# A change to a kernel

A Trainium2 kernel in raw Bass. Each change is traced through the code before it is run; then its result is given, and at the end why.

## The inputs

The reference program's inputs, by name, type and shape:

~~~text
L0_attn_X: float32 [8, 512, 128]
L0_attn_W_KQV: float32 [384, 128]
L0_attn_W_O: float32 [128, 128]
L0_ffn_norm_scale: float32 [128]
L0_ffn_gate_w: float32 [128, 8]
L0_ffn_gate_b: float32 [8]
L0_ffn_mlp1_w: float32 [8, 128, 512]
L0_ffn_mlp1_b: float32 [8, 512]
L0_ffn_mlp2_w: float32 [8, 256, 128]
L0_ffn_mlp2_b: float32 [8, 128]
~~~

## The kernel

This version passes the check below. Parts that the changes do not touch are left out, as marked.

~~~python
from contextlib import ExitStack
import numpy as np
import concourse.bass as bass
from concourse import mybir
F32 = mybir.dt.float32
BF16 = mybir.dt.bfloat16
I32 = mybir.dt.int32
U32 = mybir.dt.uint32
ALU = mybir.AluOpType
ACT = mybir.ActivationFunctionType
AX = mybir.AxisListType
P = 128
B, S, D = 8, 512, 128
H, DH = 16, 8
E, I = 8, 256
NQ = S // P
NT = B * NQ
HG = 4
NG = H // HG
HALF = H // 2
VC = 16
LIMIT, ALPHA, EPS, THETA = 7.0, 1.702, 1e-5, 10000.0
MASKED = -1e30
K_PART = (0, 0, 0, 1, 1, 2)
Q_PART = (0, 1, 2, 0, 1, 0)
MROW = 96
PT_AT = (0, 640, 1024, 512)
PT_COLS = 1280
UNITS = 5
STEPS = UNITS * H // 2
W1_AT, W2_AT, B2_AT, B1_AT = 0, 2 * I, 2 * I + 2 * D, 2 * I + 2 * D + D // 2
W_COLS = B1_AT + 8
GLU_B, LIN_LO, LIN_HI, LIN_B = (B1_AT + 2 * n for n in range(4))
NF = (B * S * 2) // P + E
XBUF, FBUF, WBUF = 3, 3, 3
MASKED_BY_PE = (0, 6, 7)
SELECTS = 3
def every_512(head):
    return bass.AP(tensor=head.tensor, offset=head.offset, ap=[head.ap[0], [512, 3], [1, P]])
def timeline():
    at = {i: [[] for _ in range(STEPS)] for i in range(-2, B + 2)}
    def put(i, k, name, which):
        at[i + k // STEPS][k % STEPS].append((name, which))
    for b in range(B):
        i = b - 2
# ... lines 46 to 58 left out
            put(b - 1, k + 2, "mout", (b, f))
            put(b - 1, k + 4, "min", (b, f))
        put(b, 5, "xv", b)
        put(b, 7, "V", b)
        for j in range(H // 2):
            if b not in MASKED_BY_PE:
                put(b, 5 * j + 5, "sel", (b, j))
        for g in range(NG):
            for kt in range(NQ):
                put(b, 10 * g + 12 + kt, "pv", (b, g, kt))
            put(b, 10 * g + 16, "oc", (b, g))
            put(b, 10 * g + 18, "OT", (b, g))
        put(b, 50, "AT", b)
        put(b, 52, "WO", b)
    put(-2, 5, "logits", 0)
    put(-2, 6, "rank", 0)
    put(-2, 6, "route", 0)
    put(-2, 8, "wload", 0)
    put(-2, 13, "rowt", 0)
    put(-2, 14, "e2", 0)
    put(-2, 15, "weigh", 0)
    put(-2, 20, "bias", 0)
    put(-1, 30, "bload", 0)
    for n in range(2 * NT):
        put(-1 if n < SCATTER_FIRST else 0, n if n < SCATTER_FIRST else (n - SCATTER_FIRST), "scatter", n)
    for n in range(NF + 2):
        i, k = 1 + n // SLOTS, (n % SLOTS) * STEPS // SLOTS
        if n < NF:
            put(i, k - 3, "xload", n)
            put(i, k - 1, "wcopy", n)
            put(i, k + 2, "H", n)
            put(i, k + 3, "tanh", n)
            put(i, k + 4, "glu", n)
        put(i, k, "F", n)
        if n >= 2:
            put(i, k + 1, "yout", n)
    for c in range(B):
        i, k = (6, 10 * c) if c < 4 else (7, 9 * (c - 4))
        for r in range(2 * NQ):
            put(i, k + r, "gather", (c, r))
        put(i, k + 8, "cload", c)
        for m, d in enumerate((9, 10, 11, 12, 14)):
            put(i, k + d, "mix", (c, m))
        put(i, k + 13, "mtanh", c)
        late = (8 - i) * STEPS + 13 if c == B - 1 else k + 8
        put(i, late, "sload", c)
        late = late + 1 if c == B - 1 else k + 15
        put(i, late, "mix", (c, 5))
        put(i, late + 1, "mix", (c, 6))
        put(i, late + 2, "out", c)
    return at
SLOTS = 15
SCATTER_FIRST = 28
TIMELINE = timeline()
RING = ("Q", "V", "F", "H", "OT", "mT", "AT", "WO")
MIX = 7
def ordinals():
    nth, count, ring = {}, {}, []
    for i, steps in TIMELINE.items():
        for step in steps:
            for name, which in step:
                count[name] = count.get(name, 0) + 1
                nth[name, which] = count[name]
                if name in RING:
                    ring.append((name, which))
    return nth, ring
NTH, RING_USERS = ordinals()
RING_AT = {user: n for n, user in enumerate(RING_USERS)}
def steps():
    for i, ks in TIMELINE.items():
        for k, events in enumerate(ks):
            yield i, k, events
def atleast(eng, sem, n):
    if n > 0:
        eng.wait_ge(sem, n)
def build(nc, x_h, wq_h, wv_h, wo_h, cos_h, sin_h, scale_h, gate_w_h, gate_b_h, w1_h, b1_h, w2_h, b2_h, out_h):
    ctx = ExitStack()
    with ctx:
        def sb(name, shape, dt=F32):
            return ctx.enter_context(nc.sbuf_tensor(name, shape, dt))
        def sem(name):
            return ctx.enter_context(nc.semaphore(name))
        weights = sb("weights", [P, E, W_COLS])
        chosen = sb("chosen", [P, WBUF, W_COLS])
        w1, b1 = weights[:, :, W1_AT:W1_AT + 2 * I], weights[:, :, B1_AT:B1_AT + 4]
        b2 = weights[:, :, B2_AT:B1_AT].bitcast(BF16)
# ... lines 145 to 158 left out
        slot = sb("slot", [P, FBUF, 2 * P])
        glu, lin, tanh_g = (sb(n, [P, 2, I]) for n in ("glu", "lin", "tanh_g"))
        hid = lin
        rowmax = sb("rowmax", [P, NQ, H])
        msplit = sb("msplit", [P, 2, NQ, 3, HALF], BF16)
# ... lines 164 to 179 left out
        bank = ctx.enter_context(nc.psum_tensor("bank", [P, 8, 512], F32))
        ST_BANK, S_BANK, PV_BANK, RING_BANK = (0, 1), (2, 3), 4, (5, 6, 7)
        LOGIT_BANK, RANK_BANK = S_BANK
        X_AT, Y_AT = slice(0, P), slice(P, 2 * P)
        NE = NT * E
        lg, oh1, oh2, sc1, sc2, posb = (t[:, n, :] for t in (glu, lin, tanh_g) for n in range(2))
        tot, inc, cmpj = (actsT[:, 0:NE], actsT[:, NE:2 * NE], acts[:, 0:NE])
        cbf = acts[:, NE:NE + NE // 2].bitcast(BF16)
        small = chosen[:, 0, :]
        desc, jot, onef, v1, v2, nte, cn, e2, p1, idf = (small[:, NT * n:NT * (n + 1)] for n in range(10))
        desc = desc[:, 0:E]
        tio = small[:, NT * 10:NT * 10 + NF]
        ecmp = chosen[:, 1, 0:NF * E]
        esum, start8 = o_sb[:, 0:NF], o_sb[:, P:P + E]
        xnT = probs[:, 0, :, :].rearrange("p a b -> p (a b)")
        zero = probs[:, 1, 0:2, :].rearrange("p a b -> p (a b)")[:, 0:NF * D // 4]
        def cbuf(n):
            return xall[:, NQ * n:NQ * (n + 1), :]
        y_in = [[cbuf(0), cbuf(1)], [cbuf(2), cbuf(3)]]
        x_c, xn_c, s_c, t_c = cbuf(4), cbuf(5), cbuf(6), cbuf(7)
        def dram(name, shape, dt=F32):
            return nc.dram_tensor(name, shape, dt).ap()
        xnT_d = dram("xnT_d", (P, B * S))
        xn_d = dram("xn_d", (B * S, D))
        s_d = dram("s_d", (B * S, D))
        sorted_d = dram("sorted_d", (NF * P, D))
        y_d = dram("y_d", (NF * P, D))
        parts_d = dram("parts_d", (2, 2, 3, DH, H * S), BF16)
        m_d = dram("m_d", (2, 3, HALF * S), BF16)
        b2_d = dram("b2_d", (3, E * D), BF16)
        small_in, big_in = sem("small_in"), sem("big_in")
        ident_made, consts_made, stacks_made = sem("ident_made"), sem("consts_made"), sem("stacks_made")
        zeroed, zero_rows, xn_out, xnT_out, bias_out, bias_in = (sem(n) for n in (
            "zeroed", "zero_rows", "xn_out", "xnT_out", "bias_out", "bias_in"))
        scattered, routed, rows_scaled, weights_made, weights_chosen = (sem(n) for n in (
            "scattered", "routed", "rows_scaled", "weights_made", "weights_chosen"))
        x_in = [sem(f"x_in{n}") for n in range(B)]
        r_dve, sq_done, xnT_copied, e2_done = sem("r_dve"), sem("sq_done"), sem("xnT_copied"), sem("e2_done")
        xnT_ready, logits_ready, ranks_ready = sem("xnT_ready"), sem("logits_ready"), sem("ranks_ready")
        rows_ready = sem("rows_ready")
        st_ready, exp_done, s_ready, max_done = (sem(n) for n in ("st_ready", "exp_done", "s_ready", "max_done"))
        selected, pv_done, o_copied, acts_done = (sem(n) for n in ("selected", "pv_done", "o_copied", "acts_done"))
        recip_done, pv_zeroed = sem("recip_done"), sem("pv_zeroed")
        split_done, m_written = sem("split_done"), [sem(f"m_written{n}") for n in range(2)]
        m_in = [sem(f"m_in{n}") for n in range(2)]
        stack_in = [[sem(f"stack{par}_in{half}") for half in range(2)] for par in range(2)]
        xq_in, xv_in = sem("xq_in"), sem("xv_in")
        roped, qk_sum, hi_done, rest_done, mid_done, low_done, parts_out = (sem(n) for n in (
            "roped", "qk_sum", "hi_done", "rest_done", "mid_done", "low_done", "parts_out"))
        ready = {n: sem(f"{n}_ready") for n in RING}
        mT_copied, v_copied, aT_copied, s_copied, s_out = (sem(n) for n in (
            "mT_copied", "v_copied", "aT_copied", "s_copied", "s_out"))
        xs_in = [sem(f"xs_in{n}") for n in range(XBUF)]
        y_out = [sem(f"y_out{n}") for n in range(FBUF)]
        slot_copied, halves_read, tanh_done, prod_done, hid_done = (sem(n) for n in (
            "slot_copied", "halves_read", "tanh_done", "prod_done", "hid_done"))
        c_in, s_in, mix_step, mix_tanh, out_done = (sem(n) for n in ("c_in", "s_in", "mix_step", "mix_tanh", "out_done"))
        gathered = [sem("gathered0"), sem("gathered1")]
        reader = {"Q": (roped, 1), "V": (v_copied, 1), "F": (slot_copied, 1), "H": (halves_read, 2),
                  "OT": (acts_done, 1), "mT": (mT_copied, 1), "AT": (aT_copied, 1), "WO": (s_copied, 1)}
        def ring_bank(user):
            return bank[:, RING_BANK[RING_AT[user] % 3], :]
        def st_units(b, k):
            return b * STEPS + k + 1
        block = ctx.enter_context(nc.Block())
        @block.sync
        def _(sp):
            x_rows = x_h.rearrange("(b t p) d -> b p t d", p=P, t=NQ)
            xn_rows = xn_d.rearrange("(b t p) d -> b p t d", p=P, t=NQ)
            s_rows = s_d.rearrange("(b t p) d -> b p t d", p=P, t=NQ)
            out_rows = out_h.rearrange("(b t p) d -> b p t d", p=P, t=NQ)
            for b in range(B):
                sp.dma_start(xall[:, NQ * b:NQ * (b + 1), :], x_rows[b]).then_inc(x_in[b], 16)
            for dst, src in ((wq[:, :], wq_h), (scale[:, :], scale_h), (gate[:, :], gate_w_h), (cos[:, :], cos_h),
                             (sin[:, :], sin_h),
                             (gate_b[:, :], gate_b_h.partition_broadcast(P).rearrange("p a e -> p (a e)")),
                             (wv[:, :], wv_h), (wo[:, :], wo_h), (b1, b1_h.rearrange("p (e n) -> p e n", e=E)), (b2_raw[:, :], b2_h)):
                sp.dma_start(dst, src).then_inc(small_in, 16)
            for b in range(B):
                sp.wait_ge(rows_ready, NQ * (b + 1))
                sp.dma_start(xn_rows[b], xall[:, NQ * b:NQ * (b + 1), :]).then_inc(xn_out, 16)
            for b in range(B):
                sp.wait_ge(xnT_copied, b + 1)
                sp.dma_start(xnT_d[:, b * S:(b + 1) * S], xnT[:, b * S:(b + 1) * S]).then_inc(xnT_out, 16)
            sp.wait_ge(zeroed, 1)
            z_d = sorted_d.rearrange("(p q r) d -> q p (r d)", p=P, q=4)
            for q in range(4):
                sp.dma_start(z_d[q], zero).then_inc(zero_rows, 16)
            for i, k, events in steps():
                for name, a in events:
# ... lines 270 to 277 left out
                    elif name == "mout":
                        b, f = a
                        sp.wait_ge(mT_copied, NTH["mT", a])
                        atleast(sp, m_in[f], 16 * b)
                        sp.dma_start(m_d[f].rearrange("c (h q) -> (c h) q", h=HALF), mT[:, f, :]).then_inc(m_written[f], 16)
                    elif name == "min":
# ... lines 284 to 288 left out
                    elif name == "parts":
                        sp.wait_ge(low_done, NTH["low", a])
                        for half in range(2):
                            atleast(sp, stack_in[a % 2][half], STACK_LOADS * 16 * (a // 2))
                        sp.dma_start(parts_d[a % 2].rearrange("a c d (h q) -> (d h) (a c) q", h=H),
                                     parts[:, :, :, :].rearrange("p a c q -> p (a c) q")).then_inc(parts_out, 16)
# ... lines 295 to 318 left out
                    elif name == "xload":
                        if a == 0:
                            sp.wait_ge(scattered, 16 * 2 * NT)
                        atleast(sp, ready["F"], a - XBUF + 1)
                        sp.dma_start(xs[:, a % XBUF, :], sorted_d[a * P:(a + 1) * P, :]).then_inc(xs_in[a % XBUF], 16)
                    elif name == "yout":
                        sp.wait_ge(slot_copied, a + 1)
                        sp.dma_start(y_d[(a - 2) * P:(a - 1) * P, :], slot[:, a % FBUF, Y_AT]).then_inc(y_out[a % FBUF], 16)
                    elif name == "WO":
                        sp.wait_ge(s_copied, a + 1)
                        sp.dma_start(s_rows[a], s_sb[:, :].rearrange("p (t d) -> p t d", t=NQ)).then_inc(s_out, 16)
                    elif name == "cload":
                        atleast(sp, mix_step, MIX * a)
                        sp.dma_start(x_c, x_rows[a]).then_inc(c_in, 16)
                        sp.dma_start(xn_c, xn_rows[a]).then_inc(c_in, 16)
                    elif name == "sload":
                        atleast(sp, mix_step, MIX * a)
                        sp.wait_ge(s_out, 16 * (a + 1))
                        sp.dma_start(s_c, s_rows[a]).then_inc(s_in, 16)
# ... lines 338 to 342 left out
            for s in range(FBUF):
                sp.wait_ge(y_out[s], 16 * NF // FBUF)
        @block.gpsimd
        def _(pool):
            n_made = [0]
            def made(ins):
                n_made[0] += 1
                ins.then_inc(consts_made, 1)
                return n_made[0]
            nc.gpsimd.memset(ident[:, :], 0.0).then_inc(ident_made, 1)
            pool.wait_ge(ident_made, 1)
            nc.gpsimd.affine_select(out=ident[:, :], in_=ident[:, :], compare_op=ALU.not_equal, fill=1.0,
                                    base=0, pattern=[[-1, P]], channel_multiplier=1).then_inc(ident_made, 1)
            nc.gpsimd.memset(zero, 0.0).then_inc(zeroed, 1)
            made(nc.gpsimd.memset(mask2[:, :, :], 0.0))
            made(nc.gpsimd.memset(ltri[:, :], 1.0))
            made(nc.gpsimd.memset(onesb[:, :], 1.0))
            b = made(nc.gpsimd.memset(ones3[:, :], 0.0))
            pool.wait_ge(consts_made, b)
            b = made(nc.gpsimd.memset(ones3[0:3, :], 1.0))
            pool.wait_ge(consts_made, b)
            made(nc.gpsimd.affine_select(out=mask2[:, :, :], in_=mask2[:, :, :], compare_op=ALU.is_ge, fill=MASKED,
                                         base=0, pattern=[[0, 2], [-1, P]], channel_multiplier=1))
            made(nc.gpsimd.affine_select(out=ltri[:, :], in_=ltri[:, :], compare_op=ALU.is_gt, fill=0.0,
                                         base=0, pattern=[[1, P]], channel_multiplier=-1))
            pool.wait_ge(ident_made, 2)
            made(nc.gpsimd.tensor_copy(identb[:, :], ident[:, :]))
            made(nc.gpsimd.iota(desc, pattern=[[-1, E]], base=E, channel_multiplier=0, allow_small_or_imprecise_dtypes=True))
            made(nc.gpsimd.iota(jot, pattern=[[P, NT]], base=0, channel_multiplier=0, allow_small_or_imprecise_dtypes=True))
            made(nc.gpsimd.iota(tio, pattern=[[1, NF]], base=0, channel_multiplier=0, allow_small_or_imprecise_dtypes=True))
            made(nc.gpsimd.memset(onef, 1.0))
            assert n_made[0] == CONSTS
            for n, t in enumerate(ks + qs):
                nc.gpsimd.memset(t[:, :, :].bitcast(F32), 0.0).then_inc(stacks_made, 1)
            nc.gpsimd.memset(vs[:, :, :, :], 0.0).then_inc(stacks_made, 1)
            nc.gpsimd.memset(weights[:, :, B2_AT:B1_AT], 0.0).then_inc(stacks_made, 1)
            pool.wait_ge(stacks_made, 6)
            for t in ks:
                nc.gpsimd.memset(t[MROW:P, :, :], 1.0).then_inc(stacks_made, 1)
            pool.wait_ge(stacks_made, 8)
            nc.gpsimd.memset(vs[:, :, :, DH:DH + 1], 1.0).then_inc(stacks_made, 1)
            assert STACK_SETS == 9
            for i, k, events in steps():
                for name, a in events:
                    if name == "sel":
                        b, j = a
                        pool.wait_ge(exp_done, st_units(b, UNITS * (j + 1) - 1))
                        h0 = 2 * j % HG
                        heads = probs[:, j // 2 % 2, h0:h0 + 2, :]
                        for blk in (every_512(heads[:, 0, :]), every_512(heads[:, 1, :]), heads[:, :, PT_AT[1]:PT_AT[1] + P]):
                            nc.gpsimd.affine_select(out=blk, in_=blk, compare_op=ALU.is_ge, fill=0.0, base=0,
                                                    pattern=[[0, blk.shape[1]], [1, P]],
                                                    channel_multiplier=-1).then_inc(selected, 1)
                    elif name == "sum":
                        pool.wait_ge(roped, NTH["Q", (a, 3)])
                        nc.gpsimd.tensor_tensor(qk[:, :, :], qk[:, :, :], qk_sin[:, :, :], ALU.add).then_inc(qk_sum, 1)
                    elif name == "rest":
                        pool.wait_ge(hi_done, NTH["hi", a])
                        nc.gpsimd.tensor_tensor(qk[:, :, :], qk[:, :, :], parts[:, :, 0, :], ALU.subtract).then_inc(rest_done, 1)
                    elif name == "low":
                        pool.wait_ge(mid_done, NTH["mid", a])
                        nc.gpsimd.tensor_tensor(parts[:, :, 2, :], qk[:, :, :], parts[:, :, 1, :], ALU.subtract).then_inc(low_done, 1)
                    elif name == "scatter":
                        if a == 0:
                            pool.wait_ge(routed, 1)
                            pool.wait_ge(rows_scaled, NT)
                            pool.wait_ge(zero_rows, 64)
                        s, t = a % 2, a // 2
                        nc.gpsimd.indirect_dma_start(
                            out=sorted_d, out_offset=bass.IndirectOffsetOnAxis(ap=index[:, s, t:t + 1], axis=0),
                            in_=xall[:, t, :], in_offset=None).then_inc(scattered, 16)
                    elif name == "gather":
                        c, r = a
                        if c == 0 and r == 0:
                            pool.wait_ge(scattered, 16 * 2 * NT)
                            for s in range(FBUF):
                                pool.wait_ge(y_out[s], 16 * NF // FBUF)
                        if r == 0 and c >= 2:
                            pool.wait_ge(mix_step, MIX * (c - 1))
                        s, t = r // NQ, r % NQ
                        nc.gpsimd.indirect_dma_start(
                            out=y_in[c % 2][s][:, t, :], out_offset=None, in_=y_d,
                            in_offset=bass.IndirectOffsetOnAxis(ap=index[:, s, NQ * c + t:NQ * c + t + 1], axis=0)
                            ).then_inc(gathered[c % 2], 16)
        @block.scalar
        def _(act):
            act.wait_ge(r_dve, R_VAR)
            nc.scalar.activation(sq[:, :], va[:, :], ACT.Sqrt).then_inc(sq_done, 1)
            for b in range(B):
                act.wait_ge(xnT_ready, b + 1)
                nc.scalar.copy(xnT[:, b * S:(b + 1) * S], bank[:, b % 4, :]).then_inc(xnT_copied, 1)
                if b == 3:
                    act.wait_ge(r_dve, R_MS)
                    nc.scalar.activation(sq[:, :], va[:, :], ACT.Sqrt).then_inc(sq_done, 1)
            def exponentials(b, k):
# ... lines 438 to 454 left out
            for i, k, events in steps():
                if 0 <= i < B:
                    exponentials(i, k)
                for name, a in events:
                    if name == "oc":
                        b, g = a
                        act.wait_ge(pv_done, NTH["pv", (b, g, NQ - 1)])
                        atleast(act, ready["OT"], NTH["oc", a] - 1)
                        nc.scalar.copy(o_sb[:, :], bank[:, PV_BANK, :]).then_inc(o_copied, 1)
                    elif name == "V":
# ... lines 465 to 471 left out
                    elif name == "mT":
                        b, f = a
                        act.wait_ge(ready["mT"], NTH["mT", a])
                        atleast(act, m_written[f], 16 * b)
                        nc.scalar.copy(mT[:, f, :], ring_bank((name, a))[0:3 * HALF, 0:256].bitcast(BF16)).then_inc(mT_copied, 1)
                    elif name == "hi":
                        act.wait_ge(qk_sum, NTH["sum", a])
                        atleast(act, parts_out, 16 * a)
                        nc.scalar.copy(parts[:, :, 0, :], qk[:, :, :]).then_inc(hi_done, 1)
                    elif name == "mid":
                        act.wait_ge(rest_done, NTH["rest", a])
                        nc.scalar.copy(parts[:, :, 1, :], qk[:, :, :]).then_inc(mid_done, 1)
                    elif name == "e2":
                        act.wait_ge(r_dve, R_TOP)
                        nc.scalar.activation(e2, e2, ACT.Exp).then_inc(e2_done, 1)
                    elif name == "AT":
                        act.wait_ge(ready["AT"], NTH["AT", a])
                        atleast(act, ready["WO"], a)
                        nc.scalar.copy(actsT[:, :], ring_bank((name, a))).then_inc(aT_copied, 1)
                    elif name == "WO":
                        act.wait_ge(ready["WO"], NTH["WO", a])
                        nc.scalar.copy(s_sb[:, :], ring_bank((name, a))).then_inc(s_copied, 1)
                    elif name == "wcopy":
                        if a == 0:
                            act.wait_ge(routed, 1)
                            act.wait_ge(weights_made, 1)
                            act.wait_ge(bias_in, 16)
                        atleast(act, ready["F"], a)
                        e = act.value_load(expert[0:1, a:a + 1], min_val=0, max_val=E - 1)
                        src = weights[:, :, :].rearrange("p e n -> p (e n)")[:, bass.ds(e * W_COLS, W_COLS)]
                        nc.scalar.copy(chosen[:, a % WBUF, :], src).then_inc(weights_chosen, 1)
                    elif name == "F":
                        act.wait_ge(ready["F"], a + 1)
                        if a - FBUF >= 2:
                            act.wait_ge(y_out[a % FBUF], 16 * youts(a - FBUF))
                        cols = slot_columns(a)
                        nc.scalar.copy(slot[:, a % FBUF, cols], ring_bank((name, a))[:, cols]).then_inc(slot_copied, 1)
                    elif name == "tanh":
                        act.wait_ge(halves_read, 2 * a + 1)
                        atleast(act, prod_done, a - 1)
                        nc.scalar.activation(tanh_g[:, a % 2, :], glu[:, a % 2, :], ACT.Tanh, scale=ALPHA / 2).then_inc(tanh_done, 1)
                    elif name == "mtanh":
                        act.wait_ge(mix_step, MIX * a + 4)
                        nc.scalar.activation(y_in[a % 2][1], y_in[a % 2][0], ACT.Tanh, scale=0.5).then_inc(mix_tanh, 1)
        @block.vector
        def _(dve):
            n_r = [0]
            def link(ins):
                n_r[0] += 1
                ins.then_inc(r_dve, 1)
                dve.wait_ge(r_dve, n_r[0])
            v = nc.vector
            for t in range(NT):
                if t % NQ == 0:
                    dve.wait_ge(x_in[t // NQ], 16)
                ins = v.bn_stats(stats[:, t, :], xall[:, t, :])
            link(ins)
            for t in range(NT):
                ins = v.bn_aggr(mv[:, t, :], stats[:, t, :])
            link(ins)
            link(v.tensor_scalar(va[:, :], mv[:, :, 1], EPS, None, ALU.add))
            assert n_r[0] == R_VAR
            def rsqrt(dst, n_act):
                dve.wait_ge(sq_done, n_act)
                link(v.reciprocal(dst, sq[:, :]))
                link(v.tensor_tensor(rt[:, :], dst, dst, ALU.mult))
                link(v.tensor_tensor(rt[:, :], rt[:, :], va[:, :], ALU.mult))
                link(v.tensor_scalar(rt[:, :], rt[:, :], -0.5, 1.5, ALU.mult, ALU.add))
                link(v.tensor_tensor(dst, dst, rt[:, :], ALU.mult))
            rsqrt(rs[:, :], 1)
            link(v.tensor_tensor(rt[:, :], rs[:, :], rs[:, :], ALU.mult))
            link(v.tensor_tensor(rt[:, :], rt[:, :], mv[:, :, 1], ALU.mult))
            link(v.tensor_scalar(va[:, :], rt[:, :], EPS, None, ALU.add))
            assert n_r[0] == R_MS
            for t in range(NT):
# ... lines 547 to 549 left out
            dve.wait_ge(small_in, 16 * SMALL_LOADS)
            link(v.tensor_scalar(gate[:, :], gate[:, :], scale[:, 0:1], None, ALU.mult))
            assert n_r[0] == R_GATE
            rsqrt(rr[:, :], 2)
            def te(ap):
                return ap.rearrange("p (t e) -> p t e", e=E)
            def et(ap):
                return ap.rearrange("p (e t) -> p e t", e=E)
            def over_e(ap):
                return ap.unsqueeze(2).to_broadcast([P, NT, E])
            def over_t(ap):
                return ap.unsqueeze(1).to_broadcast([P, NT, E])
            def top(vm, oh):
                link(v.tensor_reduce(vm, te(lg), AX.X, ALU.max))
                link(v.tensor_tensor(te(sc1), te(lg), over_e(vm), ALU.is_ge))
                link(v.tensor_tensor(te(sc1), te(sc1), over_t(desc), ALU.mult))
                link(v.tensor_reduce(idf, te(sc1), AX.X, ALU.max))
                link(v.tensor_tensor(te(oh), over_t(desc), over_e(idf), ALU.is_equal))
            def route():
                dve.wait_ge(logits_ready, 1)
                dve.wait_ge(consts_made, CONSTS)
                link(v.tensor_tensor(te(lg), te(bank[:, LOGIT_BANK, 0:NE]), over_e(rr[:, :]), ALU.mult))
                link(v.tensor_tensor(te(lg), te(lg), over_t(gate_b[:, :]), ALU.add))
                top(v1, oh1)
                link(v.scalar_tensor_tensor(te(lg), te(oh1), MASKED, te(lg), ALU.mult, ALU.add))
                top(v2, oh2)
                link(v.tensor_tensor(cbf, oh1, oh2, ALU.add))
                assert n_r[0] == R_CNT
                link(v.tensor_tensor(e2, v2, v1, ALU.subtract))
# ... lines 579 to 581 left out
                for e in range(E):
                    ins = v.tensor_tensor_scan(et(inc)[:, e, :], onef, et(tot)[:, e, :], 0.0, ALU.mult, ALU.add)
                link(ins)
                link(v.tensor_tensor(et(cmpj), et(inc)[:, :, NT - 1:NT].to_broadcast([P, E, NT]),
                                     jot.unsqueeze(1).to_broadcast([P, E, NT]), ALU.is_gt))
                link(v.tensor_reduce(nte[:, 0:E], et(cmpj), AX.X, ALU.add))
                link(v.tensor_tensor_scan(cn[:, 0:E], onef[:, 0:E], nte[:, 0:E], 0.0, ALU.mult, ALU.add))
                link(v.tensor_tensor(start8, cn[:, 0:E], nte[:, 0:E], ALU.subtract))
                link(v.tensor_tensor(et(inc), et(inc), et(tot), ALU.subtract))
                link(v.tensor_tensor(te(posb), te(bank[:, RANK_BANK, 0:NE]), et(inc).rearrange("p e t -> p t e"), ALU.add))
                assert n_r[0] == R_RANKS
                link(v.scalar_tensor_tensor(te(posb), over_t(start8), float(P), te(posb), ALU.mult, ALU.add))
                for s, oh in enumerate((oh1, oh2)):
                    link(v.tensor_tensor(sc2, oh, posb, ALU.mult))
                    link(v.tensor_reduce(idf, te(sc2), AX.X, ALU.add))
                    link(v.tensor_copy(index[:, s, :], idf))
                e_cmp = ecmp[0:1, :].rearrange("p (t e) -> p t e", e=E)
                link(v.tensor_tensor(e_cmp, tio[0:1, :].unsqueeze(2).to_broadcast([1, NF, E]),
                                     cn[0:1, 0:E].unsqueeze(1).to_broadcast([1, NF, E]), ALU.is_ge))
                link(v.tensor_reduce(esum[0:1, :], e_cmp, AX.X, ALU.add))
                v.tensor_scalar(expert[:, :], esum[0:1, :], float(E - 1), None, ALU.min).then_inc(routed, 1)
            def row_maxima(b, k):
                u, j = k % UNITS, k // UNITS
# ... lines 605 to 615 left out
            for i, k, events in steps():
                if -1 <= i < B - 1:
                    row_maxima(i + 1, k)
                for name, a in events:
                    if name == "msplit":
# ... lines 621 to 626 left out
                        nm = msplit[:, f, :, :, :]
                        v.tensor_scalar(nm[:, :, 0, :], mx, -1.0, None, ALU.mult).then_inc(split_done, 1)
                        dve.wait_ge(split_done, done + 1)
                        v.scalar_tensor_tensor(mrest[:, :, :], mx, -1.0, nm[:, :, 0, :], ALU.mult, ALU.subtract).then_inc(split_done, 1)
# ... lines 631 to 636 left out
                    elif name == "rowt":
                        dve.wait_ge(xn_out, 16 * B)
                        dve.wait_ge(xnT_ready, B)
                        for t in range(NT):
                            v.tensor_scalar(xall[:, t, :], xall[:, t, :], rr[:, t:t + 1], None, ALU.mult).then_inc(rows_scaled, 1)
                    elif name == "weigh":
                        dve.wait_ge(e2_done, 1)
                        link(v.tensor_scalar(p1, e2, 1.0, None, ALU.add))
                        link(v.reciprocal(p1, p1))
                        link(v.tensor_scalar(wts[:, 0, :], p1, 0.5, None, ALU.mult))
                        link(v.tensor_tensor(wts[:, 1, :], wts[:, 0, :], e2, ALU.mult))
                    elif name == "bias":
                        dve.wait_ge(big_in, 32)
                        v.tensor_scalar(w1, w1, scale[:, 0:1], None, ALU.mult)
                        lin_b = b1[:, :, 2:4]
                        v.tensor_scalar(weights[:, :, LIN_HI:LIN_HI + 2], lin_b, -1.0, LIMIT, ALU.mult, ALU.add)
                        link(v.tensor_scalar(weights[:, :, LIN_B:LIN_B + 2], lin_b, 1.0, None, ALU.add))
                        link(v.tensor_scalar(weights[:, :, LIN_LO:LIN_LO + 2], lin_b, -1.0, -LIMIT, ALU.mult, ALU.add))
                        link(v.tensor_scalar(b2_raw[:, :], b2_raw[:, :], 2.0, None, ALU.mult))
                        link(v.tensor_copy(b2_parts[:, 0, :], b2_raw[:, :]))
                        link(v.tensor_tensor(b2_raw[:, :], b2_raw[:, :], b2_parts[:, 0, :], ALU.subtract))
                        link(v.tensor_copy(b2_parts[:, 1, :], b2_raw[:, :]))
                        v.tensor_tensor(b2_parts[:, 2, :], b2_raw[:, :], b2_parts[:, 1, :], ALU.subtract).then_inc(weights_made, 1)
                    elif name == "Q":
                        b, c = a
                        dve.wait_ge(ready["Q"], NTH["Q", a])
                        if c == 0:
                            atleast(dve, low_done, b)
                        dst, tab = ((qk, cos), (qk_sin, sin))[c % 2]
                        v.tensor_tensor(dst[:, c // 2, :], ring_bank((name, a)), tab[:, :], ALU.mult).then_inc(roped, 1)
                    elif name == "H":
                        src = ring_bank((name, a))
                        w = chosen[:, a % WBUF, :]
                        dve.wait_ge(ready["H"], a + 1)
                        for c in range(2):
                            ins = v.tensor_scalar(glu[:, a % 2, P * c:P * (c + 1)], src[:, P * c:P * (c + 1)],
                                                  w[:, GLU_B + c:GLU_B + c + 1], LIMIT, ALU.add, ALU.min)
                        ins.then_inc(halves_read, 1)
                        for c in range(2):
                            ins = v.tensor_scalar(lin[:, a % 2, P * c:P * (c + 1)], src[:, I + P * c:I + P * (c + 1)],
                                                  w[:, LIN_LO + c:LIN_LO + c + 1], w[:, LIN_HI + c:LIN_HI + c + 1],
                                                  ALU.max, ALU.min)
                        ins.then_inc(halves_read, 1)
                    elif name == "glu":
                        dve.wait_ge(tanh_done, a + 1)
                        v.scalar_tensor_tensor(glu[:, a % 2, :], tanh_g[:, a % 2, :], 1.0, glu[:, a % 2, :],
                                               ALU.add, ALU.mult).then_inc(prod_done, 1)
                        dve.wait_ge(prod_done, a + 1)
                        for c in range(2):
                            at = slice(P * c, P * (c + 1))
                            ins = v.scalar_tensor_tensor(hid[:, a % 2, at], lin[:, a % 2, at],
                                                         chosen[:, a % WBUF, LIN_B + c:LIN_B + c + 1], glu[:, a % 2, at],
                                                         ALU.add, ALU.mult)
                        ins.then_inc(hid_done, 1)
                    elif name == "OT":
                        b, g = a
                        dve.wait_ge(ready["OT"], NTH["OT", a])
                        o4 = ring_bank((name, a)).rearrange("p (t c r) -> p t c r", t=NQ, c=HG)
                        v.reciprocal(recip[:, :, :], o4[:, :, :, DH]).then_inc(recip_done, 1)
                        dve.wait_ge(recip_done, NTH["OT", a])
                        atleast(dve, s_out, 16 * b)
                        dst = acts[:, :].rearrange("p (t g c d) -> p t g c d", t=NQ, g=NG, c=HG)[:, :, g, :, :]
                        v.tensor_tensor(dst, o4[:, :, :, 0:DH], recip[:, :, :].unsqueeze(3).to_broadcast([P, NQ, HG, DH]),
                                        ALU.mult).then_inc(acts_done, 1)
                    elif name == "mix":
                        c, m = a
                        y1, y2 = y_in[c % 2]
                        if m in (0, 1):
                            wt = wts[:, m, NQ * c:NQ * (c + 1)].unsqueeze(2).to_broadcast([P, NQ, D])
                            dve.wait_ge(gathered[c % 2], 16 * 2 * NQ * (c // 2 + 1))
                            ins = v.tensor_tensor((y1, y2)[m], (y1, y2)[m], wt, ALU.mult)
                        else:
                            dve.wait_ge(mix_step, MIX * c + m)
                        if m == 2:
                            ins = v.tensor_tensor(y1, y1, y2, ALU.add)
                        elif m == 3:
                            dve.wait_ge(c_in, 32 * (c + 1))
                            ins = v.tensor_tensor(y1, y1, xn_c, ALU.add)
                        elif m == 4:
                            dve.wait_ge(mix_tanh, c + 1)
                            ins = v.scalar_tensor_tensor(y1, y2, 1.0, y1, ALU.add, ALU.mult)
                        elif m == 5:
                            dve.wait_ge(s_in, 16 * (c + 1))
                            ins = v.tensor_tensor(y1, y1, s_c, ALU.mult)
                        elif m == 6:
                            atleast(dve, out_done, 16 * c)
                            ins = v.scalar_tensor_tensor(t_c, y1, 0.5, x_c, ALU.mult, ALU.add)
                        ins.then_inc(mix_step, 1)
        @block.tensor
        def _(pe):
# ... lines 727 to 734 left out
            def score_keys_by_queries(b, k):
                u, j, par = k % UNITS, k // UNITS, b % 2
                ha, hb = 2 * j, 2 * j + 1
                if k in (0, STEPS // 2):
                    pe.wait_ge(m_in[k // (STEPS // 2)], 16 * (b + 1))
                atleast(pe, exp_done, st_units(b, k) - 2)
                out = bank[:, ST_BANK[k % 2], :]
                todo = {0: ((ha, 0, 0),), 1: ((ha, 3, 0), (ha, 1, 128)), 2: ((hb, 0, 0),), 3: ((hb, 3, 0), (hb, 1, 128)),
# ... lines 743 to 757 left out
            def score_queries_by_keys(b, k):
# ... lines 759 to 762 left out
                if b == 0 and k == 0:
                    pe.wait_ge(r_dve, R_RANKS)
                atleast(pe, max_done, st_units(b, k) - 2)
                out = bank[:, S_BANK[k % 2], :]
                todo = {0: ((ha, 3, 0),), 1: ((ha, 2, 0), (ha, 0, 384)), 2: ((hb, 3, 0),), 3: ((hb, 2, 0), (hb, 0, 384)),
# ... lines 768 to 779 left out
            for i, k, events in steps():
# ... lines 781 to 784 left out
                for name, a in events:
# ... lines 786 to 796 left out
                    elif name == "pv":
                        b, g, kt = a
                        if kt == 0:
                            if b in MASKED_BY_PE:
                                pe.wait_ge(exp_done, st_units(b, 2 * UNITS * (g + 1) - 1))
                            else:
                                pe.wait_ge(selected, SELECTS * NTH["sel", (b, 2 * g + 1)])
                            atleast(pe, o_copied, NTH["oc", (b, g)] - 1)
                            if g == 0:
                                pe.wait_ge(v_copied, b + 1)
# ... lines 807 to 853 left out
                    elif name == "F":
                        if a == 0:
                            pe.wait_ge(weights_chosen, 1)
                        if a >= 2:
                            pe.wait_ge(hid_done, a - 1)
                            w = chosen[:, (a - 2) % WBUF, :]
                            for c in range(2):
                                nc.tensor.matmul(dst[:, Y_AT], hid[:, a % 2, P * c:P * (c + 1)],
                                                 w[:, W2_AT + D * c:W2_AT + D * (c + 1)], start=(c == 0), stop=False)
                            ins = nc.tensor.matmul(dst[:, Y_AT], ones3[:, :], w[:, B2_AT:B1_AT].bitcast(BF16), start=False, stop=True)
# ... lines 864 to 866 left out
                    elif name == "H":
                        pe.wait_ge(slot_copied, a + 1)
                        pe.wait_ge(weights_chosen, a + 1)
                        w = chosen[:, a % WBUF, :]
                        for c in range(2 * I // P):
                            ins = nc.tensor.matmul(dst[:, P * c:P * (c + 1)], w[:, P * c:P * (c + 1)], slot[:, a % FBUF, X_AT],
                                                   start=True, stop=True)
                    ins.then_inc(ready[name], 1)
SMALL_LOADS, STACK_LOADS = 10, 9
CONSTS, STACK_SETS = 12, 9
R_VAR, R_MS, R_GATE, R_CNT, R_TOP, R_RANKS = 3, 11, 12, 31, 32, 40
def slot_columns(n):
    return slice(0 if n < NF else P, P if n < 2 else 2 * P)
def youts(n):
    return len(range(n, 1, -FBUF))
def rope_tables():
    inv = (1.0 / np.float32(THETA) ** (np.arange(0, DH, 2, dtype=np.float32) / np.float32(DH))).astype(np.float32)
    f = np.arange(S, dtype=np.float32)[None, :] * inv[:, None]
    cos, sin = np.cos(f.astype(np.float64)), np.sin(f.astype(np.float64))
    cos = np.repeat(cos, 2, axis=0)
    sin = np.stack([-sin, sin], axis=1).reshape(DH, S)
    return tuple(np.ascontiguousarray(np.repeat(t, H, axis=0).astype(np.float32)) for t in (cos, sin))
def kernel(L0_attn_X, L0_attn_W_KQV, L0_attn_W_O, L0_ffn_norm_scale, L0_ffn_gate_w, L0_ffn_gate_b,
# ... lines 890 to 910 left out
    aps = [nc.dram_tensor("in_" + n, a.shape, mybir.dt.from_np(a.dtype), kind="ExternalInput").ap() for n, a in arrays.items()]
    out = nc.dram_tensor("out", (B * S, D), F32, kind="ExternalOutput").ap()
# ... lines 913 to 916 left out
~~~

## The check

Each version is built for the chip and then run in the instruction-level simulator with its race detector on. The run must end, and the outputs must be finite and agree with the reference within bounds. A version can fail by a data race, a semaphore race, a deadlock, NaN or inf, wrong values, a read of memory that it has not written, or a refusal by the build. The simulator fills memory that was never written with NaN and refuses most reads of bytes that still belong to an earlier tile.

## Change 1, to the kernel above

~~~diff
--- before.py
+++ after.py
@@ -88,6 +88,7 @@
             put(i, k - 1, "wcopy", n)
             put(i, k + 2, "H", n)
             put(i, k + 3, "tanh", n)
+            put(i, k + 3, "lift", n)
             put(i, k + 4, "glu", n)
         put(i, k, "F", n)
         if n >= 2:
@@ -231,8 +232,8 @@
             "mT_copied", "v_copied", "aT_copied", "s_copied", "s_out"))
         xs_in = [sem(f"xs_in{n}") for n in range(XBUF)]
         y_out = [sem(f"y_out{n}") for n in range(FBUF)]
-        slot_copied, halves_read, tanh_done, prod_done, hid_done = (sem(n) for n in (
-            "slot_copied", "halves_read", "tanh_done", "prod_done", "hid_done"))
+        slot_copied, halves_read, tanh_done, prod_done, hid_done, lin_biased = (sem(n) for n in (
+            "slot_copied", "halves_read", "tanh_done", "prod_done", "hid_done", "lin_biased"))
         c_in, s_in, mix_step, mix_tanh, out_done = (sem(n) for n in ("c_in", "s_in", "mix_step", "mix_tanh", "out_done"))
         gathered = [sem("gathered0"), sem("gathered1")]
         reader = {"Q": (roped, 1), "V": (v_copied, 1), "F": (slot_copied, 1), "H": (halves_read, 2),
@@ -402,6 +403,15 @@
                     elif name == "low":
                         pool.wait_ge(mid_done, NTH["mid", a])
                         nc.gpsimd.tensor_tensor(parts[:, :, 2, :], qk[:, :, :], parts[:, :, 1, :], ALU.subtract).then_inc(low_done, 1)
+                    elif name == "lift":
+                        pool.wait_ge(halves_read, 2 * (a + 1))
+                        for c in range(2):
+                            at = slice(P * c, P * (c + 1))
+                            nc.gpsimd.tensor_scalar(lin[:, a % 2, at], lin[:, a % 2, at],
+                                                    chosen[:, a % WBUF, LIN_B + c:LIN_B + c + 1], None,
+                                                    ALU.add).then_inc(lin_biased, 1)
+                        pool.wait_ge(lin_biased, 2 * (a + 1))
+                        nc.gpsimd.tensor_tensor(lin[:, a % 2, :], lin[:, a % 2, :], glu[:, a % 2, :], ALU.mult).then_inc(prod_done, 1)
                     elif name == "scatter":
                         if a == 0:
                             pool.wait_ge(routed, 1)
@@ -508,7 +518,7 @@
                         nc.scalar.copy(slot[:, a % FBUF, cols], ring_bank((name, a))[:, cols]).then_inc(slot_copied, 1)
                     elif name == "tanh":
                         act.wait_ge(halves_read, 2 * a + 1)
-                        atleast(act, prod_done, a - 1)
+                        atleast(act, hid_done, a - 1)
                         nc.scalar.activation(tanh_g[:, a % 2, :], glu[:, a % 2, :], ACT.Tanh, scale=ALPHA / 2).then_inc(tanh_done, 1)
                     elif name == "mtanh":
                         act.wait_ge(mix_step, MIX * a + 4)
@@ -679,15 +689,9 @@
                         ins.then_inc(halves_read, 1)
                     elif name == "glu":
                         dve.wait_ge(tanh_done, a + 1)
-                        v.scalar_tensor_tensor(glu[:, a % 2, :], tanh_g[:, a % 2, :], 1.0, glu[:, a % 2, :],
-                                               ALU.add, ALU.mult).then_inc(prod_done, 1)
                         dve.wait_ge(prod_done, a + 1)
-                        for c in range(2):
-                            at = slice(P * c, P * (c + 1))
-                            ins = v.scalar_tensor_tensor(hid[:, a % 2, at], lin[:, a % 2, at],
-                                                         chosen[:, a % WBUF, LIN_B + c:LIN_B + c + 1], glu[:, a % 2, at],
-                                                         ALU.add, ALU.mult)
-                        ins.then_inc(hid_done, 1)
+                        v.scalar_tensor_tensor(hid[:, a % 2, :], tanh_g[:, a % 2, :], 1.0, lin[:, a % 2, :],
+                                               ALU.add, ALU.mult).then_inc(hid_done, 1)
                     elif name == "OT":
                         b, g = a
                         dve.wait_ge(ready["OT"], NTH["OT", a])
~~~

### Trace

1. The hunks, in order.
 - `timeline`: adds `put(i, k + 3, "lift", n)` for n < NF. It affects every engine's event list.
 - Semaphores: adds `lin_biased`.
 - Pool: a "lift" branch waits on `halves_read`, writes `lin[:, a % 2, at]` twice (reading `chosen`), increments and waits `lin_biased`, then multiplies `lin` by `glu` and increments `prod_done`.
 - ACT: "tanh" waits on `hid_done` instead of `prod_done`, still at a - 1.
 - DVE: "glu" drops the product into `glu` and the two half instructions. One instruction now reads `tanh_g` and `lin`, writes `hid` (which is `lin`) and increments `hid_done`.

2. Timeline positions. STEPS = 5*16//2 = 40. NF = 8192/128 + 8 = 72. With SLOTS = 15, k runs 0, 2, 5, 8, 10, 13, ..., 34, 37.
 - n = 0: i = 1, k = 0, so H at 2, tanh and lift at 3, glu at 4.
 - n = 14: k = 37, so lift falls at step 40, which `put` carries to (2, 0).
 - n = 71: i = 5, k = 11*40//15 = 29, so lift is at (5, 32) and glu at (5, 33).
 All indices lie in the dictionary's range of -2 to B + 1. An event name that an engine does not handle must fall through. In the ACT, DVE, SP and Pool loops, "lift" matches no other branch. The PE loop ends in `ins.then_inc(ready[name], 1)`, and its filter lies in left-out lines. "tanh" and "glu" reach that loop in the same way and are likewise outside `RING`; the filter itself is not guessed at.

3. Does the arithmetic survive? Formerly glu' = (tanh + 1)*glu and hid = (lin + LIN_B)*glu'. Now lin' = (lin + LIN_B)*glu and hid = (tanh + 1)*lin'. The three factors are the same. The lift halves use `LIN_B + c` with columns P*c to P*(c+1), the pairing of the removed lines. Only rounding order differs, in fp32.

4. Are the new Pool operands legal? `lin`, `glu` and `chosen` come from `sb`, so all are SBUF; the PSUM that GpSimd cannot reach (the Trainium skill, PSUM page) is not touched. Shapes are [128, 128] with a [128, 1] scalar, then [128, 256] for all three of `tensor_tensor`'s operands. Everything is F32 and starts at partition 0, so the two-quadrant hang of the Vector engine does not arise in the new DVE instruction either. No new SBUF space is taken, and one semaphore is added to roughly a hundred printed ones, under the 256 on the core, of which some are reserved.

5. Who writes what lift(a) reads? DVE "H" writes both halves of `glu`, increments `halves_read`, writes both halves of `lin`, and increments again. `pool.wait_ge(halves_read, 2 * (a + 1))` is 2 for a = 0, 72 for a = 35 and 144 for a = 71, which is the second increment of H(a). Is the c = 0 write covered, since only the last instruction increments? The skill makes the Vector queue strict FIFO, each operation draining before the next starts; the increment therefore follows both halves. DVE increments this semaphore in its own order, so one count names one instruction.
 `chosen[:, a % 3]` is written by ACT's wcopy(a). PE's H waits `weights_chosen, a + 1`, DVE's H waits `ready["H"], a + 1`, and lift follows DVE's H. That chain closes the read.

6. Within lift, could the product see an unbiased `lin`? The GPSIMD page warns that consecutive Pool instructions are no barrier between cores. Here `lin_biased` goes up by two per lift and `pool.wait_ge(lin_biased, 2 * (a + 1))` stands before the product: 2, 72, 144. Both halves are finished, and no other increment reaches this semaphore. The two bias instructions write disjoint columns, so they need no order between them.

7. Does DVE read a finished `lin`? The "glu" branch retains `dve.wait_ge(tanh_done, a + 1)` and `dve.wait_ge(prod_done, a + 1)`. The printed increments of `prod_done` now come only from lift, one each. For a = 0 the wait of 1 is met by the product of lift(0); for a = 71 it is 72. The product follows the bias instructions through the wait of step 6, so all Pool writes of `lin` precede the DVE instruction. That instruction writes `hid` over its own in1 with identical addresses, so each element is read before its own replacement.

8. ACT reads `glu` in tanh(a) while Pool reads it in lift(a). Is there a writer between? The in-place write of `glu` is gone, so the two reads coexist. The next writer is DVE H(a + 2). On DVE it comes after glu(a): for a = 0 step 4 against step 7, for a = 1 (k = 2) step 6 against 10. glu(a) has waited for tanh(a) and lift(a), so both readers are finished.

9. `tanh_g[a % 2]` is rewritten by tanh(a + 2). Its last reader is now the instruction that carries `hid_done`. The wait `atleast(act, hid_done, a - 1)` gives 1 for a = 2, which is glu(0); 34 for a = 35, which is glu(33); and 70 for a = 71, which is glu(69). A wait left on `prod_done` would not cover that read, but the hunk moved it. For a = 0 and 1 there is no earlier FFN reader. The aliases `sc1` and `sc2` in `tanh_g` belong to route, which precedes `routed`, needed by wcopy(0) and by the scatters.

10. Is `hid` safe for PE? F(a + 2) waits `hid_done, a + 1`, one increment by one instruction covering all 256 columns. H(a + 2) on DVE overwrites `lin[a % 2]` after `ready["H"] >= a + 3`. PE issues H(a + 2) after `slot_copied >= a + 3`, which ACT raises after `ready["F"] >= a + 3`, hence after F(a + 2) has read `hid`. The same chain keeps H(a + 2) behind the Pool product.

11. Can wcopy(a + 3) overwrite `chosen[a % 3]` under lift(a)? It waits `ready["F"] >= a + 3`, so F(a + 2) is complete; F(a + 2) waited for glu(a), which waited for lift(a)'s product and thus its bias reads. For a = 0, wcopy(3) needs F(2), hid_done 1, prod_done 1. The new reader is covered.

12. Does the extra Pool wait create a cycle? Pool is in order, so an unmet lift holds "sel", "sum", "rest", "low" and "gather" behind it.
 - lift(a) at k + 3 needs DVE H(a) at k + 2, PE H(a) at k + 2, the slot copy at k, and xload at k - 3.
 - sel(b, j) at step 5j + 5 needs exponentials through unit 5j + 4; pv at 10g + 12 needs sel at 10g + 10. These go forward in the timeline.
 - xload(0) at (0, 37) needs all 64 scatters, the last at (0, 35); the first lift is at (1, 3).
 - gather(0, 0) at (6, 0) needs all `y_out`; the last F is n = 73 at (5, 34) and its yout at (5, 35). The last lift, at (5, 32), stands before the gather on Pool.
 - tanh(a) at k + 3 needs glu(a - 2), for a = 2 step 4 against 8; glu(a) at k + 4 needs lift at k + 3.
 The edges listed here point to an earlier or the same step. Placement of "sum", "rest" and "low" is in the left-out part of `timeline`; nothing printed shows them needed by H(a) from a later step.

13. Weighing: the riskiest new access is Pool's in-place rewrite of `lin`, between DVE's write and DVE's final product. It is closed in front by `pool.wait_ge(halves_read, 2 * (a + 1))`, inside by the `lin_biased` wait and behind by `dve.wait_ge(prod_done, a + 1)`. The reuse of `tanh_g` is closed by the moved `hid_done` wait. No fault has been found, so the version should pass; the remaining doubt concerns the left-out lines.

Verdict before the run: it passes the check (chance of passing: 90 in 100).

### Result

The version passed the check.

## Why change 1 passed

A near version was refused by the build:

~~~text
ValueError: I-1048: Engine Pool is invalid for TensorScalarPtr instruction. Must be DVE. A scalar_tensor_tensor runs only on the Vector engine (DVE), and the compiler refuses the program. Use nc.vector.scalar_tensor_tensor
  line 916, in kernel: build(nc, *aps, out)
  line 346, in build: @block.gpsimd
  line 410, in _: ins = nc.gpsimd.scalar_tensor_tensor(lin[:, a % 2, at], lin[:, a % 2, at],
~~~

From that version to this one:

~~~diff
--- before.py
+++ after.py
@@ -233,6 +233,6 @@
         xs_in = [sem(f"xs_in{n}") for n in range(XBUF)]
         y_out = [sem(f"y_out{n}") for n in range(FBUF)]
-        slot_copied, halves_read, tanh_done, prod_done, hid_done = (sem(n) for n in (
-            "slot_copied", "halves_read", "tanh_done", "prod_done", "hid_done"))
+        slot_copied, halves_read, tanh_done, prod_done, hid_done, lin_biased = (sem(n) for n in (
+            "slot_copied", "halves_read", "tanh_done", "prod_done", "hid_done", "lin_biased"))
         c_in, s_in, mix_step, mix_tanh, out_done = (sem(n) for n in ("c_in", "s_in", "mix_step", "mix_tanh", "out_done"))
         gathered = [sem("gathered0"), sem("gathered1")]
@@ -408,8 +408,9 @@
                         for c in range(2):
                             at = slice(P * c, P * (c + 1))
-                            ins = nc.gpsimd.scalar_tensor_tensor(lin[:, a % 2, at], lin[:, a % 2, at],
-                                                                 chosen[:, a % WBUF, LIN_B + c:LIN_B + c + 1], glu[:, a % 2, at],
-                                                                 ALU.add, ALU.mult)
-                        ins.then_inc(prod_done, 1)
+                            nc.gpsimd.tensor_scalar(lin[:, a % 2, at], lin[:, a % 2, at],
+                                                    chosen[:, a % WBUF, LIN_B + c:LIN_B + c + 1], None,
+                                                    ALU.add).then_inc(lin_biased, 1)
+                        pool.wait_ge(lin_biased, 2 * (a + 1))
+                        nc.gpsimd.tensor_tensor(lin[:, a % 2, :], lin[:, a % 2, :], glu[:, a % 2, :], ALU.mult).then_inc(prod_done, 1)
                     elif name == "scatter":
                         if a == 0:
~~~

The place most easily broken is the choice of Pool instruction. GpSimd replaces the Vector engine for (lin + LIN_B)*glu, and the near version issued each half of it as one `nc.gpsimd.scalar_tensor_tensor`. The build refused it at that call: "Engine Pool is invalid for TensorScalarPtr instruction. Must be DVE." The rule comes from the message, not a skill page. This version issues `nc.gpsimd.tensor_scalar` with the bias, then `nc.gpsimd.tensor_tensor` with `glu`. This build accepted both.

The split makes the product read the `lin` that the two bias instructions wrote. `pool.wait_ge(lin_biased, 2 * (a + 1))` orders that: 2 for a = 0 and 144 for a = 71. No run of a version without that wait is shown. The GPSIMD page says that consecutive Pool instructions are no barrier between cores; here each core reads back its own partitions, so the wait is the plain ordering in the code.

Around the pair, `halves_read` at 2 * (a + 1) follows the Vector engine's writes, `prod_done` at a + 1 holds its final product, and the moved `hid_done` wait keeps tanh(a) from overwriting `tanh_g` under glu(a - 2). The remaining `scalar_tensor_tensor` stays on `v`, the engine that the message demands.

On a chip. No chip run of this version is shown, and a pass in the simulator leaves that open.

The trace in hindsight. The forecast was right. Steps 6 to 10 decided the ordering and their numbers recount correctly. Step 4 asked about operand memory, shapes and partitions but never whether Pool may run `tensor_scalar`, the kind of question the near version failed; the accepted build settles it for this instruction. Step 5 is false in "each operation draining before the next starts": the Vector page says that an operation that is not held starts earlier, and that the drain is no visibility fence. Its verdict stands on the strict FIFO queue and on the passing race check. Step 9 misnames the aliases: by the order of the comprehension `sc1` is `lin[:, 1, :]`, and `tanh_g` holds `sc2` and `posb`; route uses all of them before `routed`, so its conclusion stands. Steps 2 and 12 left the PE event filter and the placement of "sum", "rest" and "low" open, in left-out lines; the pass shows no failure there.

To carry over. When elementwise work moves from the Vector engine to Pool, check that Pool may run that very instruction as well as the memory of its operands; if one fused instruction becomes two, check the wait between them.
